# A change to a kernel

A Trainium2 kernel in Tile for eight cores. Each change is traced through the code before it is run; then its result is given, and at the end why.

## The inputs

From the reference program:

~~~python
kernel_name = 'mk_decoder_postln_d1_seqx_r4_5c9d6a'
~~~

The reference program's inputs, by name, type and shape, before any split over the cores:

~~~text
x: bfloat16 [16, 256, 256]
ctx_1024: bfloat16 [16, 77, 256]
L0_attn_W_qkv: bfloat16 [256, 768]
L0_attn_W_out: bfloat16 [256, 256]
L0_xattn_Wq: bfloat16 [256, 256]
L0_xattn_bq: bfloat16 [256]
L0_xattn_Wk: bfloat16 [256, 256]
L0_xattn_bk: bfloat16 [256]
L0_xattn_Wv: bfloat16 [256, 256]
L0_xattn_bv: bfloat16 [256]
L0_xattn_Wo: bfloat16 [256, 256]
L0_xattn_bo: bfloat16 [256]
L0_ffn_router_w: bfloat16 [256, 14]
L0_ffn_w1: bfloat16 [14, 256, 512]
L0_ffn_b1: bfloat16 [14, 512]
L0_ffn_w2: bfloat16 [14, 512, 256]
L0_ffn_b2: bfloat16 [14, 256]
~~~

## The kernel

This version passes the check below.

~~~python
import numpy as np
import ml_dtypes
from concourse import mybir, bass
from concourse.libnrt import (
    logical_to_physical_core_id,
    PhysicalAddress,
    get_dma_mask_from_physical,
)
F32 = mybir.dt.float32
BF = mybir.dt.bfloat16
I16 = mybir.dt.int16
I32 = mybir.dt.int32
U32 = mybir.dt.uint32
A = mybir.AluOpType
AF = mybir.ActivationFunctionType
X = mybir.AxisListType.X
NE = 14
BLK = 64
NS = NE * BLK
ND = 7
NSLOT = NS + BLK * ND
def input_shard_spec():
    c = ("core_a", "core_b", "hbm")
    return {"x": (c, None, None), "ctx_1024": (c, None, None)}
def _consts():
    p = np.arange(128)
    keys = [t for t in range(128) if t % 2 == (t // 16) % 2]
    parts = {
        "ident": np.eye(128),
        "sel": p[:, None] == np.array(keys)[None, :],
        "mk8": np.repeat(p[:, None] // 16 == np.arange(8)[None, :], 64, axis=1),
        "tri": (p[:, None] < p[None, :]),
        "mv8": np.repeat(p[:, None] // 13 == np.arange(8)[None, :], 17, axis=1),
        "h2": p[:, None] // 64 == np.arange(2)[None, :],
    }
    off, cols, arrs = {}, 0, []
    for k, v in parts.items():
        v = np.asarray(v, np.float32)
        off[k] = (cols, v.shape[1])
        cols += v.shape[1]
        arrs.append(v)
    blob = np.concatenate(arrs, axis=1).astype(ml_dtypes.bfloat16)
    r = np.arange(16)
    rows = np.concatenate([
        np.where(r[:, None] == np.arange(1024)[None, :] // 64, -1.0, 0.0),
        np.where(r[:, None] == np.arange(208)[None, :] // 13, -1.0, 0.0),
        np.repeat(r[:, None] == np.arange(NE)[None, :], BLK, axis=1),
    ], axis=1).astype(ml_dtypes.bfloat16)
    f = np.zeros((128, 64), np.float32)
    f[:, 0:14] = np.arange(14)[None, :]
    f[:, 14:21] = 64 * np.arange(1, 8)[None, :]
    f[:, 21:28] = np.arange(7)[None, :]
    f[:, 42] = 1e-5
    f[:, 43] = p
    for j in range(11):
        f[:, 44 + j] = p + 128 * j
    it = np.broadcast_to(np.arange(NSLOT, dtype=np.int16)[None, :], (128, NSLOT))
    return off, blob, rows, f, np.ascontiguousarray(it)
def kernel(tc, ins, outs):
    nc = tc.nc
    out = outs[0]
    PE, V, S, G = nc.tensor, nc.vector, nc.scalar, nc.gpsimd
    off, blob, rows, fconst, iot = _consts()
    d_blob = nc.inline_tensor(blob, name="cblob")
    d_rows = nc.inline_tensor(rows, name="crows")
    d_f = nc.inline_tensor(fconst, name="cf32")
    d_it = nc.inline_tensor(iot, name="ciota")
    with (
        tc.tile_pool(name="sb", bufs=1) as sb,
        tc.tile_pool(name="wk", bufs=4) as wk,
        tc.tile_pool(name="sm", bufs=8) as sm,
        tc.tile_pool(name="ps", bufs=8, space=bass.MemoryType.PSUM) as ps,
    ):
        sa_cm = tc.tile_pool(name="sa", bufs=1)
        sa = sa_cm.__enter__()
        def bank(dt=F32):
            return ps.tile([128, 512 if dt == F32 else 1024], dt, tag="b", name="bank")
        x_sb = sa.tile([128, 4, 256], BF, name="x_sb")
        wqkv = sa.tile([128, 2, 768], BF, name="wqkv")
        cb = sb.tile([128, blob.shape[1]], BF, name="cb")
        rowc = sb.tile([128, rows.shape[1]], BF, name="rowc")
        cf = sb.tile([128, 64], F32, name="cf")
        ctx = sa.tile([128, 2, 256], BF, name="ctx")
        wout = sa.tile([128, 2, 256], BF, name="wout")
        wx = sa.tile([128, 4, 2, 256], BF, name="wx")
        brow = sa.tile([128, 256], BF, name="brow")
        rw = sb.tile([128, 2, 14], BF, name="rw")
        b1 = sb.tile([128, 512], BF, name="b1")
        b2 = sb.tile([128, 256], BF, name="b2")
        it = sb.tile([128, NSLOT], I16, name="it")
        w1 = sb.tile([128, NE, 2, 512], BF, name="w1")
        w2 = sb.tile([128, NE, 4, 256], BF, name="w2")
        wd1 = sb.tile([128, ND, 2, 512], BF, name="wd1")
        wd2 = sb.tile([128, ND, 4, 256], BF, name="wd2")
        ones = sb.tile([128, 128], BF, name="ones")
        VB = sa.tile([128, 4, 8, 2, 17], BF, name="VB")
        CVA = sa.tile([128, 2, 8, 2, 17], BF, name="CVA")
        CVB = sa.tile([128, 2, 2, 8, 17], BF, name="CVB")
        mxs = sa.tile([128, 4, 128], BF, name="mxs")
        mxc = sa.tile([128, 4, 128], BF, name="mxc")
        nc.sync.dma_start(x_sb[:], ins["x"].rearrange("b (s p) d -> p (b s) d", p=128))
        nc.scalar.dma_start(cb[:], d_blob[:, :])
        nc.sync.dma_start(wqkv[:], ins["L0_attn_W_qkv"].rearrange("(c p) f -> p c f", p=128))
        S.preload_act_table_set("natural_log_exp_and_others")
        V.memset(rowc[:], 0.0)
        V.memset(mxs[:], 0.0)
        V.memset(VB[:], 0.0)
        V.memset(ones[:], 1.0)
        G.memset(brow[:], 0.0)
        G.memset(mxc[:], 0.0)
        G.memset(CVA[:], 0.0)
        G.memset(b1[:], 0.0)
        G.memset(b2[:], 0.0)
        nc.sync.dma_start(rowc[0:16], d_rows[:, :])
        nc.sync.dma_start(cf[:], d_f[:, :])
        nc.sync.dma_start(ctx[0:77], ins["ctx_1024"].rearrange("b s d -> s b d"))
        for i, n in ((1, "Wk"), (2, "Wv"), (0, "Wq"), (3, "Wo")):
            if i == 3:
                nc.sync.dma_start(wout[:], ins["L0_attn_W_out"].rearrange("(c p) f -> p c f", p=128))
            nc.sync.dma_start(wx[:, i], ins["L0_xattn_" + n].rearrange("(c p) f -> p c f", p=128))
        for i, n in enumerate(("bq", "bk", "bv", "bo")):
            nc.sync.dma_start(brow[i:i + 1], ins["L0_xattn_" + n][:].unsqueeze(0))
        nc.sync.dma_start(rw[:], ins["L0_ffn_router_w"].rearrange("(c p) f -> p c f", p=128))
        nc.sync.dma_start(it[:], d_it[:, :])
        nc.sync.dma_start(b1[0:14], ins["L0_ffn_b1"][:, :])
        nc.sync.dma_start(b2[0:14], ins["L0_ffn_b2"][:, :])
        for g in range(2):
            es = slice(g * 7, g * 7 + 7)
            nc.sync.dma_start(w1[:, es], ins["L0_ffn_w1"][es].rearrange("e (c p) f -> p e c f", p=128))
            nc.sync.dma_start(w2[:, es], ins["L0_ffn_w2"][es].rearrange("e (c p) f -> p e c f", p=128))
        def C(k):
            o, n = off[k]
            return cb[:, o:o + n]
        ident, tri, sel = C("ident"), C("tri"), C("sel")
        mk8 = C("mk8").rearrange("p (h k) -> p h k", h=8)
        selA, selB, ind = rowc[:, 0:1024], rowc[:, 1024:1232], rowc[:, 1232:1232 + NS]
        iota14, thr, iota7, zeros14 = cf[:, 0:14], cf[:, 14:21], cf[:, 21:28], cf[:, 28:42]
        eps, pidx = cf[:, 42:43], cf[:, 43:44]
        xT = sa.tile([128, 2, 512], BF, name="xT")
        xkT = sa.tile([128, 2, 4, 64], BF, name="xkT")
        qT = sa.tile([128, 2, 512], BF, name="qT")
        kT = sa.tile([128, 2, 4, 64], BF, name="kT")
        KB = sa.tile([128, 2, 4, 8, 64], BF, name="KB")
        ctxT = sa.tile([128, 2, 2, 77], BF, name="ctxT")
        ctxB = sa.tile([128, 2, 2, 8, 13], BF, name="ctxB")
        wxT = sa.tile([128, 4, 2, 256], BF, name="wxT")
        bT = sa.tile([128, 2, 4], F32, name="bT")
        ckT = sa.tile([128, 2, 2, 77], BF, name="ckT")
        CKA = sa.tile([128, 2, 2, 8, 64], BF, name="CKA")
        CKB = sa.tile([128, 2, 2, 8, 13], BF, name="CKB")
        x1 = sa.tile([128, 4, 256], BF, name="x1")
        x1T = sa.tile([128, 2, 512], BF, name="x1T")
        cqT = sa.tile([128, 2, 512], BF, name="cqT")
        x2 = sb.tile([128, 4, 256], BF, name="x2")
        x2T = sb.tile([128, 2, 512], BF, name="x2T")
        xk_ps = bank()
        for t in range(4):
            for c in range(2):
                PE.matmul(xk_ps[:, c * 256 + t * 64:c * 256 + (t + 1) * 64], x_sb[:, t, c * 128:(c + 1) * 128], sel,
                          start=True, stop=True)
        V.tensor_copy(xkT[:].rearrange("p c s k -> p (c s k)"), xk_ps[:])
        xp = bank(BF)
        for c in range(2):
            for t in range(4):
                PE.transpose(xp[:, c * 512 + t * 128:c * 512 + (t + 1) * 128], x_sb[:, t, c * 128:(c + 1) * 128], ident)
            S.copy(xT[:, c, :], xp[:, c * 512:(c + 1) * 512])
        k_ps = bank()
        for m in range(2):
            for c in range(2):
                PE.matmul(k_ps[:, m * 256:(m + 1) * 256], wqkv[:, c, 256 + m * 128:256 + (m + 1) * 128],
                          xkT[:, c].rearrange("p s k -> p (s k)"), start=c == 0, stop=c == 1)
        V.tensor_copy(kT[:].rearrange("p m s k -> p (m s k)"), k_ps[:])
        for m in range(2):
            q_ps = bank()
            for c in range(2):
                PE.matmul(q_ps[:], wqkv[:, c, m * 128:(m + 1) * 128], xT[:, c, :], start=c == 0, stop=c == 1)
            S.copy(qT[:, m, :], q_ps[:])
        for s in range(4):
            V.tensor_tensor(KB[:, :, s], kT[:, :, s].unsqueeze(2).to_broadcast([128, 2, 8, 64]),
                            mk8.unsqueeze(1).to_broadcast([128, 2, 8, 64]), A.mult)
        v_ps = bank()
        for s in range(4):
            for w in range(2):
                for c in range(2):
                    PE.matmul(v_ps[w * 64:(w + 1) * 64, s * 128:(s + 1) * 128], xkT[:, c, s, :],
                              wqkv[:, c, 512:768].rearrange("p (r h d) -> p r h d", h=2, d=16)[:, :, w, :],
                              start=c == 0, stop=c == 1)
        for w in range(2):
            pr = slice(w * 64, (w + 1) * 64)
            for s in range(4):
                (S.copy if w else V.tensor_copy)(
                    VB[pr, s, :, w, 0:16], v_ps[pr, s * 128:(s + 1) * 128].rearrange("p (r d) -> p r d", d=16))
            V.memset(VB[pr, :, :, w, 16], 1.0)
            G.memset(CVA[pr, :, :, w, 16], 1.0)
        def cross_prep():
            cp = bank(BF)
            for b in range(2):
                for c in range(2):
                    PE.transpose(cp[:, (c * 2 + b) * 78:(c * 2 + b) * 78 + 77], ctx[0:77, b, c * 128:(c + 1) * 128], ident[0:77, 0:77])
            for c in range(2):
                PE.transpose(cp[:, 512 + c * 128:512 + (c + 1) * 128], brow[:, c * 128:(c + 1) * 128], ident)
            S.copy(ctxT[:].rearrange("p c b k -> p (c b) k"), cp[:, 0:312].rearrange("p (g k) -> p g k", k=78)[:, :, 0:77])
            V.tensor_copy(bT[:], cp[:, 512:768].rearrange("p (c k) -> p c k", c=2)[:, :, 0:4])
            yield
            for c in range(2):
                V.tensor_copy(ctxB[:, c], ctxT[:, c, :, 64:77].unsqueeze(2).to_broadcast([128, 2, 8, 13]))
            for n, i in enumerate((1, 2, 0, 3)):
                wp = bank(BF)
                for c in range(2):
                    for e in range(2):
                        PE.transpose(wp[:, c * 256 + e * 128:c * 256 + (e + 1) * 128], wx[:, i, e, c * 128:(c + 1) * 128], ident)
                S.copy(wxT[:, i].rearrange("p c e -> p (c e)"), wp[:, 0:512])
                if n == 0:
                    yield
                    ck_ps = bank()
                    for m in range(2):
                        for c in range(2):
                            PE.matmul(ck_ps[:, m * 154:(m + 1) * 154], wxT[:, 1, c, m * 128:(m + 1) * 128],
                                      ctxT[:, c].rearrange("p b k -> p (b k)"), start=c == 0, stop=c == 1)
                    for m in range(2):
                        V.tensor_scalar(ckT[:, m].rearrange("p b k -> p (b k)"), ck_ps[:, m * 154:(m + 1) * 154],
                                        bT[:, m, 1:2], None, A.add)
                    for m in range(2):
                        V.tensor_tensor(CKA[:, m], ckT[:, m, :, 0:64].unsqueeze(2).to_broadcast([128, 2, 8, 64]),
                                        mk8.unsqueeze(1).to_broadcast([128, 2, 8, 64]), A.mult)
                        V.tensor_tensor(CKB[:, m], ckT[:, m, :, 64:77].unsqueeze(2).to_broadcast([128, 2, 8, 13]),
                                        mk8[:, :, 0:13].unsqueeze(1).to_broadcast([128, 2, 8, 13]), A.mult)
                if n == 1:
                    yield
                    v_ps = bank()
                    for b in range(2):
                        for w in range(2):
                            o = v_ps[w * 64:(w + 1) * 64, b * 128:(b + 1) * 128]
                            vw = lambda a: a.rearrange("p (r h d) -> p r h d", h=2, d=16)[:, :, w, :]
                            for c in range(2):
                                PE.matmul(o, ctxT[:, c, b, 0:64], vw(wxT[:, 2, c, :]), start=c == 0, stop=False)
                            PE.matmul(o, ind[:, 128:192], vw(brow[:]), start=False, stop=True)
                    for b in range(2):
                        for w in range(2):
                            pr = slice(w * 64, (w + 1) * 64)
                            (S.copy if w else V.tensor_copy)(
                                CVA[pr, b, :, w, 0:16], v_ps[pr, b * 128:(b + 1) * 128].rearrange("p (r d) -> p r d", d=16))
                    v_ps = bank()
                    for b in range(2):
                        o = v_ps[0:104, b * 256:(b + 1) * 256]
                        for c in range(2):
                            PE.matmul(o, ctxB[:, c, b].rearrange("p w k -> p (w k)"), wxT[:, 2, c, :], start=c == 0, stop=False)
                        PE.matmul(o, ind[:, 128:129].to_broadcast([128, 104]), brow[:], start=False, stop=True)
                        V.tensor_tensor(CVB[0:104, b, :, :, 0:16], o.rearrange("p (r h d) -> p r h d", h=8, d=16),
                                        mv8[:, :, 0:16].unsqueeze(1).to_broadcast([104, 2, 8, 16]), A.mult)
                        V.tensor_copy(CVB[0:104, b, :, :, 16], mv8[:, :, 16].unsqueeze(1).to_broadcast([104, 2, 8]))
                yield
        def layernorm(src, dst, act):
            st = sm.tile([128, 6], F32, name="st")
            mv = sm.tile([128, 2], F32, name="mv")
            ve = sm.tile([128, 1], F32, name="ve")
            rs = sm.tile([128, 1], F32, name="rs")
            V.bn_stats(st[:], src)
            V.bn_aggr(mv[:], st[:])
            S.activation(ve[:], mv[:, 1:2], AF.Ln, bias=eps)
            S.activation(rs[:], ve[:], AF.Exp, scale=-0.5)
            if act:
                ng = sm.tile([128, 1], F32, name="ng")
                nb = sm.tile([128, 1], F32, name="nb")
                V.tensor_scalar(ng[:], mv[:, 0:1], -1.0, None, A.mult)
                S.activation(nb[:], rs[:], AF.Copy, scale=ng[:])
                S.activation(dst, src, AF.Identity, bias=nb[:], scale=rs[:])
            else:
                V.tensor_scalar(dst, src, mv[:, 0:1], rs[:], A.subtract, A.mult)
        def transpose2(src, dst):
            tp = bank(BF)
            for c in range(2):
                PE.transpose(tp[:, c * 128:(c + 1) * 128], src[:, c * 128:(c + 1) * 128], ident)
            S.copy(dst, tp[:, 0:256].rearrange("p (c t) -> p c t", c=2))
        def max_rows(mx):
            mt_ps = bank(BF)
            PE.transpose(mt_ps[:, 0:128], mx, ident)
            mt = sm.tile([128, 128], BF, name="mt")
            S.copy(mt[:], mt_ps[:, 0:128])
            return mt
        def attn_out(o_ps):
            ov = o_ps[:, 0:272].rearrange("p (h d) -> p h d", d=17)
            rc = sm.tile([128, 16], F32, name="rc")
            V.reciprocal(rc[:], ov[:, :, 16])
            y = wk.tile([128, 256], BF, name="y")
            V.tensor_tensor(y[:].rearrange("p (h d) -> p h d", d=16), ov[:, :, 0:16],
                            rc[:].unsqueeze(2).to_broadcast([128, 16, 16]), A.mult)
            return y
        def project(yT, res, wo, bias):
            z = bank()
            PE.matmul(z[:, 0:256], ident, res, start=True, stop=False)
            if bias:
                PE.matmul(z[:, 0:256], ind[:, 192:193].to_broadcast([128, 128]), brow[:], start=False, stop=False)
            for c in range(2):
                PE.matmul(z[:, 0:256], yT[:, c, :], wo(c), start=False, stop=c == 1)
            return z
        oh = sb.tile([128, 4, 14], BF, name="oh")
        ohT = sb.tile([14, 4, 128], BF, name="ohT")
        idx = sb.tile([128, 4, 8], U32, name="idx")
        a64 = sb.tile([128, 4], F32, name="a64")
        rk = sb.tile([128, 4], F32, name="rk")
        sumexp = sb.tile([128, 4], F32, name="sumexp")
        wgt = sb.tile([128, 4], F32, name="wgt")
        Sst = sb.tile([128, 4, NS], BF, name="Sst")
        Sov = sb.tile([128, 4, 64 * ND], BF, name="Sov")
        mv8 = C("mv8")[0:104].rearrange("p (h d) -> p h d", h=8)
        last_exp = [None]
        def after(inst, prev):
            tc.add_manual_dep(
                inst.ins, prev.ins.name,
                mybir.DependencyInfo(mybir.DependencyClass.NoSync, mybir.DependencyReason.DATA),
                reason="table load order")
        def tile_steps(t):
            b = t // 2
            tok = slice(t * 128, (t + 1) * 128)
            for m in range(2):
                s_ps = bank()
                PE.matmul(s_ps[:], qT[:, m, tok], KB[:, m, t].rearrange("p h k -> p (h k)"), start=True, stop=True)
                V.tensor_reduce(mxs[:, t, m * 8:(m + 1) * 8], s_ps[:].rearrange("p (h k) -> p h k", k=64), X, A.max)
            yield
            mt = max_rows(mxs[:, t, :])
            yield
            P = wk.tile([128, 10, 128], BF, name="P")
            for m in range(2):
                t_ps = bank()
                for r in range(4):
                    o = t_ps[:, r * 128:(r + 1) * 128]
                    h0 = m * 8 + 2 * r
                    PE.matmul(o, KB[:, m, t, 2 * r:2 * r + 2, :].rearrange("p h k -> p (h k)"), qT[:, m, tok], start=True, stop=False)
                    PE.matmul(o, selA[:, h0 * 64:(h0 + 2) * 64], mt[:], start=False, stop=True)
                S.activation(P[:, m * 4:(m + 1) * 4, :].rearrange("p r q -> p (r q)"), t_ps[:], AF.Exp, scale=0.25)
            yield
            o_ps = bank()
            for r in range(8):
                PE.matmul(o_ps[:, r * 34:(r + 1) * 34], P[:, r, :], VB[:, t, r].rearrange("p h d -> p (h d)"), start=True, stop=True)
            y = attn_out(o_ps)
            yield
            yT = wk.tile([128, 2, 128], BF, name="yT")
            transpose2(y, yT[:])
            yield
            z = project(yT, x_sb[:, t, :], lambda c: wout[:, c, :], False)
            layernorm(z[:, 0:256], x1[:, t, :], False)
            yield
            transpose2(x1[:, t, :], x1T[:, :, tok])
            yield
            cq_ps = bank()
            for m in range(2):
                o = cq_ps[:, m * 128:(m + 1) * 128]
                for c in range(2):
                    PE.matmul(o, wxT[:, 0, c, m * 128:(m + 1) * 128], x1T[:, c, tok], start=c == 0, stop=c == 1)
            for m in range(2):
                S.activation(cqT[:, m, tok], cq_ps[:, m * 128:(m + 1) * 128], AF.Identity, bias=bT[:, m, 0:1])
            yield
            mxb = sm.tile([128, 16], BF, name="cmxb")
            sb_ps = bank()
            for m in range(2):
                s_ps = bank()
                PE.matmul(s_ps[:], cqT[:, m, tok], CKA[:, m, b].rearrange("p h k -> p (h k)"), start=True, stop=True)
                PE.matmul(sb_ps[:, m * 104:(m + 1) * 104], cqT[:, m, tok], CKB[:, m, b].rearrange("p h k -> p (h k)"), start=True, stop=True)
                V.tensor_reduce(mxc[:, t, m * 8:(m + 1) * 8], s_ps[:].rearrange("p (h k) -> p h k", k=64), X, A.max)
            V.tensor_reduce(mxb[:], sb_ps[:, 0:208].rearrange("p (h k) -> p h k", k=13), X, A.max)
            V.tensor_tensor(mxc[:, t, 0:16], mxc[:, t, 0:16], mxb[:], A.max)
            yield
            mt = max_rows(mxc[:, t, :])
            yield
            P = wk.tile([128, 10, 128], BF, name="P")
            for m in range(2):
                t_ps = bank()
                for r in range(4):
                    o = t_ps[:, r * 128:(r + 1) * 128]
                    h0 = m * 8 + 2 * r
                    PE.matmul(o, CKA[:, m, b, 2 * r:2 * r + 2, :].rearrange("p h k -> p (h k)"), cqT[:, m, tok], start=True, stop=False)
                    PE.matmul(o, selA[:, h0 * 64:(h0 + 2) * 64], mt[:], start=False, stop=True)
                S.activation(P[:, m * 4:(m + 1) * 4, :].rearrange("p r q -> p (r q)"), t_ps[:], AF.Exp, scale=0.25)
            t_ps = bank()
            for m in range(2):
                o = t_ps[0:104, m * 128:(m + 1) * 128]
                PE.matmul(o, CKB[:, m, b].rearrange("p h k -> p (h k)"), cqT[:, m, tok], start=True, stop=False)
                PE.matmul(o, selB[:, m * 104:(m + 1) * 104], mt[:], start=False, stop=True)
            S.activation(P[0:104, 8:10, :].rearrange("p r q -> p (r q)"), t_ps[0:104, 0:256], AF.Exp, scale=0.25)
            yield
            o_ps = bank()
            for m in range(2):
                PE.matmul(o_ps[:, m * 136:(m + 1) * 136], P[0:104, 8 + m, :], CVB[0:104, b, m].rearrange("p h d -> p (h d)"), start=True, stop=False, skip_group_check=True)
                for r in range(4 * m, 4 * m + 4):
                    PE.matmul(o_ps[:, r * 34:(r + 1) * 34], P[:, r, :], CVA[:, b, r].rearrange("p h d -> p (h d)"), start=False, stop=r == 4 * m + 3, skip_group_check=True)
            y = attn_out(o_ps)
            yield
            yT = wk.tile([128, 2, 128], BF, name="yT")
            transpose2(y, yT[:])
            yield
            z = project(yT, x1[:, t, :], lambda c: wxT[:, 3, c, :], True)
            layernorm(z[:, 0:256], x2[:, t, :], True)
            yield
            transpose2(x2[:, t, :], x2T[:, :, tok])
            yield
            lg_ps = bank()
            for c in range(2):
                PE.matmul(lg_ps[:, 0:14], x2T[:, c, tok], rw[:, c, :], start=c == 0, stop=c == 1)
            lg = lg_ps[:, 0:14]
            m8 = sm.tile([128, 8], F32, name="m8")
            nm = sm.tile([128, 1], F32, name="nm")
            V.max(m8[:], lg)
            V.max_index(idx[:, t, :], m8[:], lg)
            V.tensor_scalar(oh[:, t, :], iota14, idx[:, t, 0:1], None, A.is_equal)
            V.tensor_scalar(nm[:], m8[:, 0:1], -1.0, None, A.mult)
            V.tensor_scalar(a64[:, t:t + 1], idx[:, t, 0:1], 64.0, None, A.mult)
            ex = sm.tile([128, 14], F32, name="ex")
            last_exp[0] = S.activation(ex[:], lg, AF.Exp, bias=nm[:], accum_out=sumexp[:, t:t + 1])
            yield
            rk_ps = bank()
            for j in range(t):
                PE.matmul(rk_ps[:, 0:14], ones[:], oh[:, j, :], start=j == 0, stop=False)
            PE.matmul(rk_ps[:, 0:14], tri, oh[:, t, :], start=t == 0, stop=True)
            rj = sm.tile([128, 14], F32, name="rj")
            V.scalar_tensor_tensor(rj[:], rk_ps[:, 0:14], 1.0, oh[:, t, :], A.mult, A.mult, accum_out=rk[:, t:t + 1])
            fl = sm.tile([128, 1], F32, name="fl")
            V.tensor_scalar(fl[:], rk[:, t:t + 1], float(BLK), 4096.0, A.is_ge, A.mult)
            sl = sm.tile([128, 1], F32, name="sl")
            V.scalar_tensor_tensor(sl[:], rk[:, t:t + 1], a64[:, t:t + 1], fl[:], A.add, A.add)
            V.tensor_scalar(Sst[:, t, :], it[:, 0:NS], sl[:], None, A.is_equal)
            yield
        OFFS = (0, 0, 2, 2)
        live = [(-1, 0, cross_prep())] + [(OFFS[t], t, tile_steps(t)) for t in range(4)]
        step = 0
        while live:
            nxt = []
            for s0, t, g in live:
                if step >= s0 and next(g, 0) == 0:
                    continue
                nxt.append((s0, t, g))
            live = nxt
            step += 1
        V.reciprocal(wgt[:], sumexp[:])
        gelu_load = S.preload_act_table(AF.Gelu)
        after(gelu_load, last_exp[0])
        cnt_ps = bank()
        for j in range(4):
            PE.matmul(cnt_ps[:, 0:14], ones[:], oh[:, j, :], start=j == 0, stop=j == 3)
        cnt = sm.tile([128, 14], F32, name="cnt")
        V.tensor_copy(cnt[:], cnt_ps[:, 0:14])
        cmp = sm.tile([128, 14, 7], F32, name="cmp")
        V.tensor_tensor(cmp[:], cnt[:].unsqueeze(2).to_broadcast([128, 14, 7]), thr.unsqueeze(1).to_broadcast([128, 14, 7]), A.is_gt)
        ov = sm.tile([128, 14], F32, name="ov")
        V.tensor_reduce(ov[:], cmp[:], X, A.add)
        inc = sm.tile([128, 14], F32, name="inc")
        V.tensor_tensor_scan(inc[:], ov[:], zeros14, 0.0, A.add, A.add)
        exc = sm.tile([128, 14], F32, name="exc")
        V.tensor_tensor(exc[:], inc[:], ov[:], A.subtract)
        cmp2 = sm.tile([128, 7, 14], F32, name="cmp2")
        V.tensor_tensor(cmp2[:], inc[:].unsqueeze(1).to_broadcast([128, 7, 14]), iota7.unsqueeze(2).to_broadcast([128, 7, 14]), A.is_le)
        bef = sm.tile([128, 7], F32, name="bef")
        V.tensor_reduce(bef[:], cmp2[:], X, A.add)
        be = sm.tile([128, 7], F32, name="be")
        V.tensor_scalar(be[:], bef[:], 13.0, None, A.min)
        bei = sm.tile([128, 7], I32, name="bei")
        V.tensor_copy(bei[:], be[:])
        for j in range(ND):
            v = nc.sync.value_load(bei[0:1, j:j + 1], min_val=0, max_val=NE - 1)
            nc.sync.dma_start(wd1[:, j], ins["L0_ffn_w1"][bass.ds(v, 1)].rearrange("e (c p) f -> p (e c) f", p=128))
            nc.sync.dma_start(wd2[:, j], ins["L0_ffn_w2"][bass.ds(v, 1)].rearrange("e (c p) f -> p (e c) f", p=128))
        t1 = sm.tile([128, 4, 14], F32, name="t1")
        V.tensor_tensor(t1[:], oh[:], exc[:].unsqueeze(1).to_broadcast([128, 4, 14]), A.mult)
        ob = sm.tile([128, 4], F32, name="ob")
        V.tensor_reduce(ob[:], t1[:], X, A.add)
        ob2 = sm.tile([128, 4], F32, name="ob2")
        V.tensor_scalar(ob2[:], ob[:], 64.0, float(NS - BLK), A.mult, A.add)
        dl = sm.tile([128, 4], F32, name="dl")
        V.tensor_tensor(dl[:], ob2[:], a64[:], A.subtract)
        gd = sm.tile([128, 4], F32, name="gd")
        V.scalar_tensor_tensor(gd[:], rk[:], float(BLK), dl[:], A.is_ge, A.mult)
        s1 = sm.tile([128, 4], F32, name="s1")
        V.tensor_tensor(s1[:], rk[:], a64[:], A.add)
        slot = sm.tile([128, 4], F32, name="slot")
        V.tensor_tensor(slot[:], s1[:], gd[:], A.add)
        for t in range(4):
            V.tensor_scalar(Sov[:, t, :], it[:, NS:NSLOT], slot[:, t:t + 1], None, A.is_equal)
        ind2 = sb.tile([128, ND, 64], BF, name="ind2")
        V.tensor_scalar(ind2[:], be[:].unsqueeze(2).to_broadcast([128, ND, 64]), pidx, None, A.is_equal)
        sa_cm.__exit__(None, None, None)
        mo_cm = tc.tile_pool(name="mo", bufs=1, reuse_waits="tile")
        mo = mo_cm.__enter__()
        identf = sb.tile([128, 128], F32, name="identf")
        G.tensor_copy(identf[:], ident)
        STs = mo.tile([128, 11, 512], BF, name="STs")
        XS = mo.tile([128, 2, 3, 448], BF, name="XS")
        hid = mo.tile([128, 4, 3, 448], BF, name="hid")
        Ys = mo.tile([128, 11, 256], BF, name="Ys")
        G.memset(Ys[64:128, 10, :], 0.0)
        def dispatch(g):
            for c in range(2):
                g_ps = bank()
                for t in range(4):
                    rhs = Sst[:, t, g * 448:(g + 1) * 448] if g < 2 else Sov[:, t, :]
                    PE.matmul(g_ps[:, 0:448], x2[:, t, c * 128:(c + 1) * 128], rhs, start=t == 0, stop=t == 3)
                (V.tensor_copy if c else S.copy)(XS[:, c, g, :], g_ps[:, 0:448])
        def up(g):
            for f in range(4):
                h_ps = bank()
                rhs = ind[:, g * 448:(g + 1) * 448] if g < 2 else ind2[:].rearrange("e j s -> e (j s)")
                PE.matmul(h_ps[:, 0:448], b1[:, f * 128:(f + 1) * 128], rhs, start=True, stop=False, skip_group_check=True)
                for j in range(7):
                    for c in range(2):
                        lw = (w1[:, g * 7 + j] if g < 2 else wd1[:, j])[:, c, f * 128:(f + 1) * 128]
                        PE.matmul(h_ps[:, j * 64:(j + 1) * 64], lw, XS[:, c, g, j * 64:(j + 1) * 64],
                                  start=False, stop=(j == 6 and c == 1), skip_group_check=True)
                last_exp[0] = S.activation(hid[:, f, g, :], h_ps[:, 0:448], AF.Gelu)
        def down(qs):
            y_ps = [bank() for _ in range(2)]
            for n, q in enumerate(qs):
                for f in range(4):
                    for k in range(2):
                        e = 2 * q + k
                        if e == 21:
                            continue
                        gg, j = divmod(e, 7)
                        PE.matmul(y_ps[k][k * 64:(k + 1) * 64, n * 256:(n + 1) * 256], hid[:, f, gg, j * 64:(j + 1) * 64],
                                  w2[:, e, f, :] if gg < 2 else wd2[:, j, f, :], start=f == 0, stop=f == 3)
            for k in range(2):
                n = len(qs) - (qs[-1] == 10 and k == 1)
                (V.tensor_copy if k else S.copy)(
                    Ys[k * 64:(k + 1) * 64, qs[0]:qs[0] + n, :].rearrange("p n d -> p (n d)"),
                    y_ps[k][k * 64:(k + 1) * 64, 0:256 * n])
        dispatch(0)
        dispatch(1)
        up(0)
        sr_ps = bank()
        for t in range(4):
            PE.matmul(sr_ps[:, t * 128:(t + 1) * 128], slot[:, t:t + 1].to_broadcast([128, 128]), identf[:], start=True, stop=True)
        sr = mo.tile([128, 512], I16, name="sr")
        V.tensor_copy(sr[:], sr_ps[:])
        oT_ps = bank(BF)
        for t in range(4):
            PE.transpose(oT_ps[0:14, t * 128:(t + 1) * 128], oh[:, t, :], ident)
        S.copy(ohT[:].rearrange("e t q -> e (t q)"), oT_ps[0:14, 0:512])
        dispatch(2)
        up(1)
        for j in range(11):
            V.tensor_scalar(STs[:, j, :], sr[:], cf[:, 44 + j:45 + j], None, A.is_equal)
        for qs in ((0, 1), (2, 3), (4, 5), (6,)):
            down(qs)
        up(2)
        exp_load = S.preload_act_table_set("natural_log_exp_and_others")
        after(exp_load, last_exp[0])
        for qs in ((7, 8), (9, 10)):
            down(qs)
        evry = mo.tile([128, 8, 4, 256], BF, name="evry")
        fin = sb.tile([128, 4, 256], BF, name="fin")
        ov_ = out.rearrange("b (s p) d -> p (b s) d", p=128)
        ov8 = out.rearrange("(r b) (s p) d -> p r (b s) d", p=128, r=8)
        with tc.collective(replica_groups=[list(range(8))], shared_outs=[evry[:]], sems=4) as cc:
            for t in range(4):
                tok = slice(t * 128, (t + 1) * 128)
                c_ps = bank()
                PE.matmul(c_ps[:, 0:256], ohT[:, t, :], b2[0:14], start=True, stop=False)
                for j in range(11):
                    PE.matmul(c_ps[:, 0:256], STs[:, j, tok], Ys[:, j, :], start=False, stop=j == 10)
                z = wk.tile([128, 256], F32, name="z")
                V.scalar_tensor_tensor(z[:], c_ps[:, 0:256], wgt[:, t:t + 1], x2[:, t, :], A.mult, A.add)
                layernorm(z[:], fin[:, t, :], t % 2 == 1)
                for arm in tc.SwitchCoreId([mybir.EngineType.Pool, mybir.EngineType.SP], n=128):
                    r = arm.logical % 8
                    phys = logical_to_physical_core_id(arm.logical - r, arm.node_id_4, trn_type="TRN2")
                    pa = PhysicalAddress.from_phys(phys, node_id=arm.node_id_4)
                    if r:
                        cc.remote_dma(evry[:, r, t], fin[:, t, :], remote_sem=cc.sems[t],
                                      dma_engine_mask=get_dma_mask_from_physical(int(arm) % 128, phys),
                                      pid=pa.pnc, routing_id=pa.rid)
                    else:
                        cc.wait_entry_barrier(synchronizes=[evry[:, :, t]])
                        n = 0
                        for r2 in range(1, 8):
                            p2 = logical_to_physical_core_id(arm.logical + r2, arm.node_id_4, trn_type="TRN2")
                            n += bin(get_dma_mask_from_physical(p2, phys)).count("1")
                        cc.wait_inc(cc.sems[t], n, acquire=[evry[:, :, t]])
                        nc.sync.dma_start(ov8[:, 1:8, t, :], evry[:, 1:8, t, :])
                        nc.sync.dma_start(ov_[:, t, :], fin[:, t, :])
        mo_cm.__exit__(None, None, None)
~~~

## The check

Each version is built for the chip and then run in the instruction-level simulator with its race detector on. The run must end, and the outputs must be finite and agree with the reference within bounds. A version can fail by a data race, a semaphore race, a deadlock, NaN or inf, wrong values, a read of memory that it has not written, or a refusal by the build. The simulator fills memory that was never written with NaN and refuses most reads of bytes that still belong to an earlier tile. Tile gives a tile its slot at its first write; tiles of one tag take their slots in the order in which the code first writes them, while other ready work may be reordered; a deadlock over slots is found when the kernel is built.

## Change 1, to the kernel above

~~~diff
--- before.py
+++ after.py
@@ -420,7 +420,7 @@
             V.scalar_tensor_tensor(sl[:], rk[:, t:t + 1], a64[:, t:t + 1], fl[:], A.add, A.add)
             V.tensor_scalar(Sst[:, t, :], it[:, 0:NS], sl[:], None, A.is_equal)
             yield
-        OFFS = (0, 0, 2, 2)
+        OFFS = (0, 17, 34, 51)
         live = [(-1, 0, cross_prep())] + [(OFFS[t], t, tile_steps(t)) for t in range(4)]
         step = 0
         while live:
~~~

### Trace

1. The diff has one hunk. `OFFS = (0, 0, 2, 2)` becomes `OFFS = (0, 17, 34, 51)`. It alters the first value of `step` at which the `tile_steps(t)` generators of tiles 1 to 3 are advanced, so it changes the order in which instructions are written. It touches, through order only, the PSUM tag "b" (8 banks), the `wk` tags `P`, `y`, `yT` (4 slots), the `sm` tags (8 slots), and the shared tiles `oh`, `rk`, `sumexp`, `wxT`, `CKA`, `CVA`, `last_exp`. No shape, index or semaphore changes.

2. The driver loop. `if step >= s0 and next(g, 0) == 0: continue` drops a generator when it is exhausted, since a bare `yield` gives None and None == 0 is False. A generator not yet started short-circuits and is appended again. The yields of `tile_steps` are: row max, `max_rows`, P, attn_out, yT, layernorm 1, x1T, cq, cross max, `max_rows`, cross P, attn_out, yT, layernorm 2, x2T, logits, rank: 17. Tile 0 yields at steps 0 to 16 and ends at step 17. Tile 1 starts at 17, tile 2 at 34, tile 3 at 51 and ends at 68. At step 17 tile 0's exhausting call comes first in `live` and adds nothing. The tiles become strictly serial, and the loop terminates.

3. Does tile 0 outrun `cross_prep`? That generator has offset -1 and stands first in `live`, so its k-th advance precedes tile 0's k-th. Advance 1 writes `ctxT` and `bT`. Advance 2 writes wxT[:,1], 3 writes ckT, CKA, CKB. Advance 4 writes wxT[:,2], 5 writes CVA and CVB. Advance 6 writes wxT[:,0], 7 writes wxT[:,3], and 8 ends it. Tile 0 first reads `wxT[:, 0, c, ...]` at advance 8, CKA at 9, CVA at 12, wxT[:,3] at 14. Every writer is earlier, and this interleave is the same as with offset 0 before. Tiles 1 to 3 read them much later.

4. Cross-tile reads. `for j in range(t): PE.matmul(rk_ps[:, 0:14], ones[:], oh[:, j, :], ...)` at tile t's advance 17 needs oh of all earlier tiles, written at their advance 16. For t=3 that is step 67, while tile 2 wrote oh at step 49; for t=1 it is step 33 against 15. With t=0 the range is empty and `start=t == 0` opens the group. No unwritten column is read.

5. Could slots lock? Bank tiles are released after their last access. Within one tile the largest cluster is the cross-score step: `sb_ps` plus two `s_ps`, three banks, each reduced by VectorE from data already available. While `cross_prep` runs beside tile 0, step 4 writes two `v_ps` banks, one `wp` earlier, and tile 0's `yT` transpose bank. Each bank's readers depend only on instructions written earlier, never on a later bank's first write. With `P` at 4 slots, two are used per tile, so tile 2's first P takes tile 0's first slot, whose reader matmuls come at step 3. `mt` uses two per tile of 8 slots. `st`, `mv` use two per tile. All slot chains point backward, so no cycle forms.

6. PSUM flags. In the cross output, `start=True` for m=1 clears the bank's bits after m=0's group has finished; that order lies inside one generator step and is not moved. The Trainium skill's PSUM page says such a clear covers the whole bank on the written quadrants, so another tile's group matters only if it shares a bank; each has its own `bank()`.

7. Table order. `last_exp[0] = S.activation(ex[:], ...)` is set four times; formerly tile 3 was last, standing after tile 2 in `live`. Now tile 3 sets it at step 66, again last, so `after(gelu_load, last_exp[0])` names the same instruction. Tiles 0 to 2's exponentials are written further ahead of it than before.

8. Consumers after the loop: `V.reciprocal(wgt[:], sumexp[:])` needs four columns, one from each tile, all traced by step 66. `cnt_ps` reads all `oh`. `Sst` of each t is written at advance 17. The `sa` pool is exited after every reader is traced. The collective block keeps its waits, including `wait_entry_barrier` and `wait_inc`, and no increment moves.

9. Weighing: the change costs overlap between tiles and nothing else appears to move across a dependency. The riskiest access is tile 0's read of `wxT[:, 0]` beside `cross_prep`, closed by advance 6 preceding advance 8; next is the `oh[:, j, :]` read, closed by the 17-step spacing. The forecast is a pass.

Verdict before the run: it passes the check (chance of passing: 96 in 100).

### Result

The version passed the check.

## Why change 1 passed

A near version read memory that it had not written, or went out of bounds:

~~~text
concourse.bass_interp.WorkerFailure: Worker process crashed during simulation: 1 (exit code 1), 2 (exit code 1), 3 (exit code 1), 4 (exit code 1), 5 (exit code 1), 6 (exit code 1), 7 (exit code 1), 8 (exit code 1)
Worker 1 raised RuntimeError: Attempt to read data for sbuf tensor oh_250 (id: 46) accessed memory that's uninitialized
(The other workers' errors are in this exception's `raised`, and on stderr.)
~~~

From that version to this one:

~~~diff
--- before.py
+++ after.py
@@ -421,5 +421,5 @@
             V.tensor_scalar(Sst[:, t, :], it[:, 0:NS], sl[:], None, A.is_equal)
             yield
-        OFFS = (0, 2, 0, 2)
+        OFFS = (0, 17, 34, 51)
         live = [(-1, 0, cross_prep())] + [(OFFS[t], t, tile_steps(t)) for t in range(4)]
         step = 0
~~~

The riskiest place is the rank loop, `for j in range(t)` with `PE.matmul(rk_ps[:, 0:14], ones[:], oh[:, j, :], ...)`. Tile t reads the `oh` columns of all earlier tiles. Tile can order a read only behind writes already traced, so this rule, from the code and Tile's dependency tracking, makes the trace order decisive.

Each generator writes its column in its 16th advance, `V.tensor_scalar(oh[:, t, :], ...)`, and reads the columns of the earlier tiles in its 17th. `OFFS = (0, 17, 34, 51)` puts the writes at steps 15, 32, 49 and 66, and the reads by tiles 1, 2 and 3 at 33, 50 and 67. Each read follows every write it needs.

The near version's `OFFS = (0, 2, 0, 2)` has tile 2 read at step 16, while tile 1 writes `oh[:, 1, :]` only at step 17. That agrees with the message, which names `oh_250` as uninitialized; the column is inferred from the schedule, since the message does not print it. The original `(0, 0, 2, 2)` was protected by the same order: writes at 15, 15, 17, 17 and reads at 16, 18, 18.

`cross_prep` still keeps ahead of tile 0: `wxT[:, 0]` is written in advance 6 and read in advance 8.

On a chip. No chip run of this version is shown, and a pass in the simulator leaves that open.

The trace in hindsight. The forecast was right. Step 4 decided it: its steps 67 against 49 and 33 against 15 recount correctly, and the near version fails at exactly that read. Step 2's 17 yields and step 3's advances 6 and 8 also recount. Step 9 ranks the `wxT[:, 0]` read, whose interleave the change leaves as it was, above the `oh[:, j, :]` read that the near version broke. Step 5's claim that slot chains point backward was argued from a few clusters rather than fully enumerated; the pass settles that doubt for the build and simulator. Step 6 rests on the skill page's zero-region rule together with separate `bank()` tiles.

To carry over. When start offsets of interleaved generators change, compute for each cross-generator read the step of the read and of the write it needs, because a read traced before its writer gets no dependency on it.
